# A change to a kernel

A Trainium2 kernel in Tile. Each change is traced through the code before it is run; then its result is given, and at the end why.

## The inputs

From the reference program:

~~~python
kernel_name = 'mk_gnn_ffn_d2_gnn_r32_b5c84f'
~~~

The reference program's inputs, by name, type and shape:

~~~text
x: float32 [10000, 512]
src: int32 [5000]
dst: int32 [5000]
edge_type_2: int32 [5000]
edge_weight1: float32 [5000, 1]
L0_gnn_basis1: float32 [30, 512, 512]
L0_gnn_att1: float32 [2, 30]
L0_gnn_gate_w1: float32 [2, 512, 1]
L0_gnn_root1: float32 [512, 512]
L0_gnn_bias1: float32 [512]
L0_gnn_basis2: float32 [30, 512, 512]
L0_gnn_att2: float32 [2, 30]
L0_gnn_gate_w2: float32 [2, 512, 1]
L0_gnn_root2: float32 [512, 512]
L0_gnn_bias2: float32 [512]
L0_ffn_gate_w: float32 [512, 16]
L0_ffn_w1: float32 [16, 512, 64]
L0_ffn_b1: float32 [16, 64]
L0_ffn_w2: float32 [16, 64, 512]
L0_ffn_b2: float32 [16, 512]
L0_ffn_sw1: float32 [512, 64]
L0_ffn_sb1: float32 [64]
L0_ffn_sw2: float32 [64, 512]
L0_ffn_sb2: float32 [512]
L1_gnn_eps: float32 [4]
L1_gnn_We: float32 [4, 1, 512]
L1_gnn_be: float32 [4, 512]
L1_gnn_W1: float32 [4, 512, 512]
L1_gnn_b1: float32 [4, 512]
L1_gnn_gamma: float32 [4, 512]
L1_gnn_beta: float32 [4, 512]
L1_gnn_W2: float32 [4, 512, 512]
L1_gnn_b2: float32 [4, 512]
L1_ffn_w_up: float32 [64, 512]
L1_ffn_w_down: float32 [512, 64]
~~~

## The kernel

This version passes the check below. Parts that the changes do not touch are left out, as marked.

~~~python
from contextlib import ExitStack
import concourse.bass as bass
import concourse.tile as tile
from concourse import mybir
from concourse._compat import with_exitstack
from concourse.masks import make_identity
F32 = mybir.dt.float32
BF = mybir.dt.bfloat16
I32 = mybir.dt.int32
AF = mybir.ActivationFunctionType
OP = mybir.AluOpType
AX = mybir.AxisListType
PSUM = bass.MemoryType.PSUM
P = 128
N = 10000
D = 512
KC = D // P
E = 5000
ET = 40
# ... lines 20 to 25 stand in the diff
RELATIONS = 2
BASES = 30
EXPERTS = 16
H = 64
CAP = 625
CT = (CAP + P - 1) // P
LAYERS = 4
LN_EPS = 1e-5
BN_EPS = 1e-5
Q_EPS = 1e-5
ROUND = float(3 << 22)
def block_tiles(b):
    return [(a, min(P, N - (b * 4 + a) * P)) for a in range(4) if (b * 4 + a) * P < N]
def block_parts(b):
    tiles = block_tiles(b)
    full = sum(n == P for _, n in tiles)
    return [(P, 0, full)] + [(n, a, a + 1) for a, n in tiles if n < P]
def block_cols(b):
    return min(512, N - b * 512)
@with_exitstack
def gnn_ffn_kernel(ctx: ExitStack, tc: tile.TileContext, I, out, dram):
    nc = tc.nc
    consts = ctx.enter_context(tc.tile_pool(name="consts", bufs=1))
    xn_d = dram("xn_d", [N, D])
    r1_d = dram("r1_d", [N + SPARE, D])
    x1_d = dram("x1_d", [N + SPARE, D])
# ... lines 52 to 58 stand in the diff
    make_identity(nc, ident)
    row_i = consts.tile([P, P], I32, name="row_i")
    nc.gpsimd.iota(row_i, pattern=[[1, P]], base=0, channel_multiplier=0)
    col_i = consts.tile([P, 1], I32, name="col_i")
    nc.gpsimd.iota(col_i, pattern=[[0, 1]], base=0, channel_multiplier=1)
    irow = consts.tile([P, P], F32, name="irow")
    nc.vector.tensor_copy(irow, row_i)
    irow_b = consts.tile([P, P], BF, name="irow_b")
    nc.vector.tensor_copy(irow_b, row_i)
    ip = consts.tile([P, 1], F32, name="ip")
# ... lines 69 to 76 stand in the diff
    nc.vector.memset(ones, 1.0)
    last_p = consts.tile([P, 1], F32, name="last_p")
    nc.vector.tensor_scalar(last_p, ip, float(P - 1), None, op0=OP.is_equal)
    last_sel = consts.tile([P, P], F32, name="last_sel")
    nc.vector.tensor_scalar(last_sel, ones, last_p, None, op0=OP.mult)
    eps_t = consts.tile([P, 1], F32, name="eps_t")
    nc.vector.memset(eps_t, LN_EPS)
    def clear_spare(pool, d):
        a = SPARE // P
        zero = pool.tile([P, D], F32, name="zero")
        nc.gpsimd.memset(zero, 0.0)
        nc.sync.dma_start(
            d[N:, :].rearrange("(p a) d -> p a d", a=a),
            zero[:, None, :].to_broadcast([P, a, D]),
        )
    def rows_to(sb, d, b, store=False):
        for n, a0, a1 in block_parts(b):
            r0 = (b * 4 + a0) * P
            v = d[r0 : r0 + n * (a1 - a0), :].rearrange("(a p) d -> p a d", p=n)
            s = sb[:n, a0:a1, :]
            nc.sync.dma_start(v, s) if store else nc.sync.dma_start(s, v)
    def row_broadcast(pool, d, width, name):
        t = pool.tile([P, width], F32, name=name)
        nc.sync.dma_start(t, bass.AP(tensor=d.tensor, offset=d.offset, ap=[[0, P], [1, width]]))
        return t
    def load_square(pool, d, name):
        t = pool.tile([P, KC, D], F32, name=name)
        nc.sync.dma_start(t, d.rearrange("(k p) o -> p k o", p=P))
        return t
    evac = [0]
    def copy_out(dst, src):
        evac[0] += 1
        if evac[0] % 2:
            nc.scalar.copy(dst, src)
        else:
            nc.vector.tensor_copy(dst, src)
    def layernorm(small, dst, src, tiles, parts):
        st = small.tile([P, 4, 6], F32, name="ln_st")
        mv = small.tile([P, 4, 2], F32, name="ln_mv")
        rs = small.tile([P, 4], F32, name="ln_rs")
        for a, n in tiles:
            nc.vector.bn_stats(st[:n, a, :], src[:n, a, :])
            nc.vector.bn_aggr(mv[:n, a, :], st[:n, a, :])
        for n, a0, a1 in parts:
            nc.scalar.activation(rs[:n, a0:a1], mv[:n, a0:a1, 1], AF.Sqrt, bias=eps_t[:n], scale=1.0)
            nc.vector.reciprocal(rs[:n, a0:a1], rs[:n, a0:a1])
        for a, n in tiles:
            nc.vector.tensor_scalar(
                dst[:n, a, :], src[:n, a, :], mv[:n, a, 0:1], rs[:n, a : a + 1],
                op0=OP.subtract, op1=OP.mult,
            )
    def transposed(tp, pt, src, tiles, cols, name="xT"):
        xT = tp.tile([P, KC, 512], F32, name=name)
        for k in range(KC):
            ps = pt.tile([P, 512], F32, name="ps_t")
            for a, n in tiles:
                nc.tensor.transpose(
                    ps[:, a * P : a * P + n], src[:n, a, k * P : (k + 1) * P], ident[:n, :n]
                )
            copy_out(xT[:, k, :cols], ps[:, :cols])
        return xT
    def sort_edges(tag, key_d, partner_d, attr_d, table, wk, ps, keep):
# ... lines 139 to 152 left out
        own = wk.tile([P, ET], F32, name="own")
# ... lines 154 to 167 left out
        hits = wk.tile([P, ET, P], BF, name="hits")
# ... lines 169 to 180 left out
        stores = []
# ... lines 182 to 189 left out
        srt = keep.tile([P, ET, 4], F32, name=f"srt_{tag}")
        nc.sync.dma_start(srt, table.rearrange("(t p) c -> p t c", p=P))
        key = keep.tile([P, ET], F32, name=f"key_{tag}")
        nc.vector.tensor_copy(key, srt[:, :, 0])
        gidx = keep.tile([P, ET], I32, name=f"gidx_{tag}")
        nc.vector.tensor_copy(gidx, srt[:, :, 1])
        start = keep.tile([P, ET], F32, name=f"start_{tag}")
        ps_l = ps.tile([P, ET], F32, name="ps_s")
# ... lines 198 to 206 left out
        tno = irow[:, :ET]
        later = keep.tile([P, ET], F32, name=f"later_{tag}")
        nc.vector.tensor_tensor(later, start, tno, OP.is_lt)
        before = wk.tile([P, ET], F32, name="before")
        eq = wk.tile([P, P], F32, name="eq")
        for t in range(ET):
            ps_k = ps.tile([P, P], F32, name="ps_s")
            nc.tensor.transpose(ps_k, key[:, t : t + 1].to_broadcast([P, P]), ident)
            nc.vector.scalar_tensor_tensor(
                eq, ps_k, key[:, t : t + 1], below, op0=OP.is_equal, op1=OP.mult,
                accum_out=before[:, t : t + 1],
            )
        first = wk.tile([P, ET], F32, name="first")
        w = wk.tile([P, ET], F32, name="w_se")
        nc.vector.tensor_scalar(first, before, 0.0, None, op0=OP.is_equal)
        nc.vector.tensor_tensor(w, start, tno, OP.is_ge)
        nc.vector.tensor_mul(first, first, w)
        nc.vector.tensor_scalar(w, key, float(N), None, op0=OP.is_lt)
        nc.vector.tensor_mul(first, first, w)
        spare = wk.tile([P, ET], F32, name="spare")
        nc.vector.tensor_scalar(spare, tno, float(P), ip, op0=OP.mult, op1=OP.add)
        nc.vector.tensor_scalar(spare, spare, float(N), None, op0=OP.add)
        nc.vector.tensor_sub(w, key, spare)
        nc.vector.tensor_mul(w, w, first)
        nc.vector.tensor_add(w, w, spare)
        sidx = keep.tile([P, ET], I32, name=f"sidx_{tag}")
        nc.vector.tensor_copy(sidx, w)
        both = wk.tile([ET, 2], F32, name="both")
        for i, v in enumerate((key, start)):
            ps_f = ps.tile([P, ET], F32, name="ps_s")
            nc.tensor.matmul(ps_f[:ET, :1], lhsT=v, rhs=last_p, start=True, stop=True)
            nc.vector.tensor_copy(both[:, i : i + 1], ps_f[:ET, :1])
        f = wk.tile([ET, 4], F32, name="f_se")
        nc.vector.tensor_tensor(f[:, 0:1], both[:, 1:2], ip[:ET], OP.is_equal)
        nc.vector.tensor_scalar(f[:, 1:2], both[:, 0:1], float(N), None, op0=OP.is_lt)
        nc.vector.tensor_mul(f[:, 0:1], f[:, 0:1], f[:, 1:2])
        nc.vector.tensor_scalar(f[:, 2:3], ip[:ET], float(N + EDGE_SLOTS), None, op0=OP.add)
        nc.vector.tensor_sub(f[:, 3:4], both[:, 0:1], f[:, 2:3])
        nc.vector.tensor_mul(f[:, 3:4], f[:, 3:4], f[:, 0:1])
# ... lines 246 to 252 stand in the diff
        )
    def scatter_add(dst, idx, src):
        return nc.gpsimd.indirect_dma_start(
            out=dst, out_offset=bass.IndirectOffsetOnAxis(ap=idx, axis=0), in_=src, in_offset=None,
            compute_op=OP.add,
        )
    def relation_weights(basis, att_d, pool, stream, tag):
        att = row_broadcast(pool, att_d, RELATIONS * BASES, f"att_{tag}")
        ws = [pool.tile([P, KC, D], F32, name=f"w_{tag}_{r}") for r in range(RELATIONS)]
        for b in range(BASES):
            t = stream.tile([P, KC, D], F32, name="basis")
            nc.sync.dma_start(t, basis[b].rearrange("(k p) o -> p k o", p=P))
            for r in range(RELATIONS):
                c = att[:, r * BASES + b : r * BASES + b + 1]
                if b == 0:
                    nc.vector.tensor_scalar(ws[r], t, c, None, op0=OP.mult)
                else:
                    nc.vector.scalar_tensor_tensor(ws[r], t, c, ws[r], op0=OP.mult, op1=OP.add)
        return ws
    def rgcn_edges(tag, meta, src_d, relu, ws, gate_d, dst_d):
        with ExitStack() as s:
            fix = s.enter_context(tc.tile_pool(name=f"re_fix_{tag}", bufs=1))
            wk = s.enter_context(tc.tile_pool(name=f"re_wk_{tag}", bufs=3))
            pk = s.enter_context(tc.tile_pool(name=f"re_pk_{tag}", bufs=1, space=PSUM))
            pa = s.enter_context(tc.tile_pool(name=f"re_pa_{tag}", bufs=3, space=PSUM))
            po = s.enter_context(tc.tile_pool(name=f"re_po_{tag}", bufs=2, space=PSUM))
            gate = row_broadcast(fix, gate_d, RELATIONS * D, "gate")
            of_rel = fix.tile([P, ET, RELATIONS], F32, name="of_rel")
            nc.vector.tensor_scalar(of_rel[:, :, 0], meta["attr"], 0.0, None, op0=OP.is_equal)
            nc.vector.tensor_scalar(of_rel[:, :, 1], meta["attr"], 0.0, None, op0=OP.not_equal)
            ps_f = pk.tile([RELATIONS * ET, D], F32, name="ps_f")
            stores = []
            def through_weights(aT, m):
                ps_o = po.tile([P, D], F32, name="ps_o")
# ... lines 287 to 314 left out
                ps_k = pk.tile([P, P], F32, name="ps_k")
                nc.tensor.transpose(ps_k, kt.to_broadcast([P, P]), ident)
                same = wk.tile([P, RELATIONS, P], F32, name="same")
                over = wk.tile([P, RELATIONS, ET], F32, name="over")
# ... lines 319 to 331 left out
                    ps_a = pa.tile([P, 2, RELATIONS * P], F32, name="ps_a")
# ... lines 333 to 349 left out
                ps_a = pa.tile([P, 2, RELATIONS * P], F32, name="ps_a")
# ... lines 351 to 359 left out
    def rgcn_nodes(src_d, root, bias, dst_d, pools, norm_d=None, plus_d=None):
        ld, tp, small, pt, po = pools
        for b in range(NB):
            tiles, parts, cols = block_tiles(b), block_parts(b), block_cols(b)
            x = ld.tile([P, 4, D], F32, name="x_in")
# ... lines 365 to 382 left out
                ps_o = po.tile([P, D], F32, name="ps_o")
# ... lines 384 to 392 left out
    meta_pool = ctx.enter_context(tc.tile_pool(name="meta", bufs=1))
    with ExitStack() as s:
        wpool = s.enter_context(tc.tile_pool(name="w_rel1", bufs=1))
        with ExitStack() as n:
            ld = n.enter_context(tc.tile_pool(name="ld1", bufs=2))
            tp = n.enter_context(tc.tile_pool(name="tp1", bufs=2))
            fix = n.enter_context(tc.tile_pool(name="fix1", bufs=1))
            small = n.enter_context(tc.tile_pool(name="small1", bufs=3))
            wk = n.enter_context(tc.tile_pool(name="sort1", bufs=1))
            stream = n.enter_context(tc.tile_pool(name="stream1", bufs=2))
            pt = n.enter_context(tc.tile_pool(name="pt1", bufs=3, space=PSUM))
            po = n.enter_context(tc.tile_pool(name="po1", bufs=3, space=PSUM))
            ps = n.enter_context(tc.tile_pool(name="ps1", bufs=2, space=PSUM))
            clear_spare(fix, r1_d)
            root = load_square(fix, I["L0_gnn_root1"], "root")
            bias = row_broadcast(fix, I["L0_gnn_bias1"], D, "bias")
            rgcn_nodes(I["x"], root, bias, r1_d, (ld, tp, small, pt, po), norm_d=xn_d)
            by_src = sort_edges("s", I["src"], I["dst"], I["edge_type_2"], by_src_d, wk, ps, meta_pool)
            ws = relation_weights(I["L0_gnn_basis1"], I["L0_gnn_att1"], wpool, stream, "1")
        rgcn_edges("1", by_src, xn_d, False, ws, I["L0_gnn_gate_w1"], r1_d)
    with ExitStack() as s:
        wpool = s.enter_context(tc.tile_pool(name="w_rel2", bufs=1))
        with ExitStack() as n:
            ld = n.enter_context(tc.tile_pool(name="ld2", bufs=2))
            tp = n.enter_context(tc.tile_pool(name="tp2", bufs=2))
            fix = n.enter_context(tc.tile_pool(name="fix2", bufs=1))
            small = n.enter_context(tc.tile_pool(name="small2", bufs=3))
            wk = n.enter_context(tc.tile_pool(name="sort2", bufs=1))
            stream = n.enter_context(tc.tile_pool(name="stream2", bufs=2))
            pt = n.enter_context(tc.tile_pool(name="pt2", bufs=3, space=PSUM))
            po = n.enter_context(tc.tile_pool(name="po2", bufs=3, space=PSUM))
            ps = n.enter_context(tc.tile_pool(name="ps2", bufs=2, space=PSUM))
            clear_spare(fix, x1_d)
            root = load_square(fix, I["L0_gnn_root2"], "root")
            bias = row_broadcast(fix, I["L0_gnn_bias2"], D, "bias")
# ... lines 428 to 433 stand in the diff
        prob = fx.tile([P, NT, EXPERTS], F32, name="prob")
        nc.vector.memset(prob, -1.0)
        tok = fx.tile([P, EXPERTS, CT], I32, name="tok")
        score = fx.tile([P, EXPERTS, CT], F32, name="score")
        w1 = fx.tile([P, EXPERTS, KC, H], F32, name="w1")
        w2 = fx.tile([H + 1, EXPERTS, D], F32, name="w2")
        b1 = fx.tile([H, EXPERTS], F32, name="b1")
        hs = []
        for i in range(2):
            h = fx.tile([H + 1, 5 * P], F32, name=f"hs{i}")
            nc.vector.memset(h[H : H + 1, :], 1.0)
            hs.append(h)
        with ExitStack() as n:
            fix = n.enter_context(tc.tile_pool(name="ffn_fix", bufs=1))
            ld = n.enter_context(tc.tile_pool(name="ffn_ld", bufs=2))
            tp = n.enter_context(tc.tile_pool(name="ffn_tp", bufs=2))
            small = n.enter_context(tc.tile_pool(name="ffn_small", bufs=3))
            pt = n.enter_context(tc.tile_pool(name="ffn_pt", bufs=3, space=PSUM))
            pl = n.enter_context(tc.tile_pool(name="ffn_pl", bufs=2, space=PSUM))
            ph = n.enter_context(tc.tile_pool(name="ffn_ph", bufs=1, space=PSUM))
            po = n.enter_context(tc.tile_pool(name="ffn_po", bufs=2, space=PSUM))
# ... lines 455 to 463 left out
            for b in range(NB):
                tiles, parts, cols = block_tiles(b), block_parts(b), block_cols(b)
                x = ld.tile([P, 4, D], F32, name="x_in")
# ... lines 467 to 492 left out
                ps_h = ph.tile([H, 512], F32, name="ps_h")
# ... lines 494 to 500 left out
                    ps_o = po.tile([P, D], F32, name="ps_o")
# ... lines 502 to 506 left out
        with nc.allow_non_contiguous_dma(reason="small, once"):
# ... lines 508 to 511 left out
        with ExitStack() as n:
            wk = n.enter_context(tc.tile_pool(name="top_wk", bufs=1))
            oh = n.enter_context(tc.tile_pool(name="top_oh", bufs=3))
            pc = n.enter_context(tc.tile_pool(name="top_pc", bufs=2, space=PSUM))
            pr = n.enter_context(tc.tile_pool(name="top_pr", bufs=1, space=PSUM))
# ... lines 517 to 524 left out
                ps = pc.tile([P, EXPERTS], F32, name="ps_c")
# ... lines 526 to 545 left out
            tot = wk.tile(full, F32, name="tot")
# ... lines 547 to 553 left out
                    ps = pc.tile([P, 512], F32, name="ps_c")
# ... lines 555 to 566 left out
                    ps = pc.tile([P, 512], F32, name="ps_c")
# ... lines 568 to 577 left out
            part_i = wk.tile(full, I32, name="part_i")
            lo = wk.tile(full, BF, name="lo")
            hi = wk.tile(full, BF, name="hi")
# ... lines 581 to 594 left out
            ps_t = pr.tile([P, EXPERTS, 5, CT], F32, name="ps_t")
            for t in range(NT):
                at = oh.tile([P, EXPERTS, P], BF, name="at")
# ... lines 598 to 601 left out
                of = oh.tile([P, EXPERTS, CT], BF, name="of")
# ... lines 603 to 625 left out
        with ExitStack() as n:
            tp = n.enter_context(tc.tile_pool(name="ex_tp", bufs=2))
            wk = n.enter_context(tc.tile_pool(name="ex_wk", bufs=6))
            pt = n.enter_context(tc.tile_pool(name="ex_pt", bufs=3, space=PSUM))
            ph = n.enter_context(tc.tile_pool(name="ex_ph", bufs=2, space=PSUM))
            po = n.enter_context(tc.tile_pool(name="ex_po", bufs=3, space=PSUM))
            for e in range(EXPERTS):
                chunks = [(c, min(P, CAP - c * P)) for c in range(CT)]
                xT = tp.tile([P, KC, CT * P], F32, name="xT")
                for c, n_ in chunks:
                    x = wk.tile([P, D], F32, name="x_tok")
                    gather(x[:n_], xf_d, tok[:n_, e, c : c + 1])
                    ps = pt.tile([P, KC, P], F32, name="ps_t")
# ... lines 639 to 644 left out
                for c0, c1 in ((0, 512), (512, CAP)):
                    ps_h = ph.tile([H, 512], F32, name="ps_h")
                    for k in range(KC):
                        nc.tensor.matmul(
                            ps_h[:, : c1 - c0], lhsT=w1[:, e, k, :], rhs=xT[:, k, c0:c1],
                            start=k == 0, stop=k == KC - 1,
                        )
                    nc.scalar.activation(
                        h[:H, c0:c1], ps_h[:, : c1 - c0], AF.Gelu_apprx_tanh, bias=b1[:, e : e + 1], scale=1.0
                    )
                stores = []
                for c, n_ in chunks:
                    ps_y = po.tile([P, D], F32, name="ps_y")
                    nc.tensor.matmul(
                        ps_y[:n_], lhsT=h[:, c * P : c * P + n_], rhs=w2[:, e, :], start=True, stop=True
                    )
                    y = wk.tile([P, D], F32, name="y")
                    nc.vector.tensor_scalar(y[:n_], ps_y[:n_], score[:n_, e, c : c + 1], None, op0=OP.mult)
                    st = scatter_add(x2_d, tok[:n_, e, c : c + 1], y[:n_])
                    for o in stores:
                        tc.declare_no_dep(st.ins, o.ins, reason="an expert takes a token once")
                    stores.append(st)
    gx = ctx.enter_context(tc.tile_pool(name="gine_fix", bufs=1))
    one_eps = row_broadcast(gx, I["L1_gnn_eps"], LAYERS, "one_eps")
# ... lines 669 to 684 stand in the diff
            s_ = wk.tile([P, 4], F32, name=f"s_{name}")
            mag = wk.tile([P, flat_w.shape[1]], F32, name=f"mag_{name}")
            nc.vector.memset(s_[:, 0:1], 0.0)
            nc.vector.tensor_reduce(s_[:rows, 0:1], flat_w, AX.X, OP.add, apply_absolute_value=True)
            ps_s = ps.tile([P, 1], F32, name="ps_s")
            nc.tensor.matmul(ps_s, lhsT=ones, rhs=s_[:, 0:1], start=True, stop=True)
            nc.vector.tensor_scalar(s_[:, 1:2], ps_s, 1.0 / (H * D), Q_EPS, op0=OP.mult, op1=OP.max)
            nc.vector.reciprocal(s_[:, 2:3], s_[:, 1:2])
            nc.vector.tensor_scalar(mag[:rows], flat_w, s_[:rows, 2:3], ROUND, op0=OP.mult, op1=OP.add)
            nc.vector.tensor_scalar(mag[:rows], mag[:rows], ROUND, 1.0, op0=OP.subtract, op1=OP.min)
            nc.vector.tensor_scalar(flat_w, mag[:rows], -1.0, s_[:rows, 1:2], op0=OP.max, op1=OP.mult)
        up = wk.tile([H, D], F32, name="up")
        nc.sync.dma_start(up, I["L1_ffn_w_up"])
        ternary(up, H, "up")
        down = wk.tile([P, KC, H], F32, name="down")
        nc.sync.dma_start(down, I["L1_ffn_w_down"].rearrange("(k p) h -> p k h", p=P))
        ternary(down, P, "down")
        for k in range(KC):
            ps_u = ps.tile([P, P], F32, name="ps_u")
            nc.tensor.transpose(ps_u[:, :H], up[:, k * P : (k + 1) * P], ident[:H, :H])
            nc.vector.tensor_copy(upT[:, k, :], ps_u[:, :H])
# ... lines 706 to 767 stand in the diff
        sc = small.tile([P, 6], F32, name="f_sc")
        nc.vector.bn_stats(st[:n], x[:n])
        nc.vector.bn_aggr(mv[:n], st[:n])
        nc.scalar.activation(sc[:n, 0:1], mv[:n, 1:2], AF.Sqrt, bias=eps_t[:n], scale=1.0)
        nc.vector.reciprocal(sc[:n, 0:1], sc[:n, 0:1])
        q = wk.tile([P, D], F32, name="q")
        nc.vector.tensor_scalar(
            q[:n], x[:n], mv[:n, 0:1], sc[:n, 0:1], op0=OP.subtract, op1=OP.mult
        )
        def quantize(v, s_):
            nc.vector.tensor_reduce(s_[:, 0:1], v, AX.X, OP.max, apply_absolute_value=True)
            nc.vector.tensor_scalar(s_[:, 0:1], s_[:, 0:1], Q_EPS, None, op0=OP.max)
            nc.vector.reciprocal(s_[:, 0:1], s_[:, 0:1])
            nc.vector.tensor_scalar(s_[:, 0:1], s_[:, 0:1], 127.0, None, op0=OP.mult)
            nc.vector.reciprocal(s_[:, 1:2], s_[:, 0:1])
            nc.vector.tensor_scalar(v, v, s_[:, 0:1], ROUND, op0=OP.mult, op1=OP.add)
            nc.vector.tensor_scalar(v, v, ROUND, 127.0, op0=OP.subtract, op1=OP.min)
            nc.vector.tensor_scalar(v, v, -128.0, s_[:, 1:2], op0=OP.max, op1=OP.mult)
        quantize(q[:n], sc[:n, 1:3])
        ps_q = pt.tile([P, KC, P], F32, name="ps_q")
        for k in range(KC):
            nc.tensor.transpose(ps_q[:, k, :n], q[:n, k * P : (k + 1) * P], ident[:n, :n])
        qT = wk.tile([P, KC, P], F32, name="qT")
        nc.scalar.copy(qT[:, :, :n], ps_q[:, :, :n])
        ps_h = pm.tile([P, P], F32, name="ps_m")
        for k in range(KC):
            nc.tensor.matmul(
                ps_h[:n, :H], lhsT=qT[:, k, :n], rhs=upT[:, k, :], start=k == 0, stop=k == KC - 1
            )
        h = small.tile([P, H], F32, name="h")
        nc.vector.tensor_scalar(h[:n], ps_h[:n, :H], 0.0, ROUND, op0=OP.max, op1=OP.add)
        nc.vector.tensor_scalar(h[:n], h[:n], ROUND, 127.0, op0=OP.subtract, op1=OP.min)
        quantize(h[:n], sc[:n, 3:5])
        ps_g = pm.tile([P, P], F32, name="ps_m")
        nc.tensor.transpose(ps_g[:H, :n], h[:n], ident[:n, :n])
        hT = small.tile([H, P], F32, name="hT")
        nc.scalar.copy(hT[:, :n], ps_g[:H, :n])
# ... lines 805 to 843 stand in the diff
            nc.vector.reciprocal(sm[:, :, 2], sm[:, :, 2])
# ... lines 845 to 889 stand in the diff
    import concourse.bacc as bacc
    from concourse.bass_utils import run_bass_kernel_spmd
    nc = bacc.Bacc("TRN2", target_bir_lowering=False, num_devices=1)
    arrays, args = {}, {}
    for name, a in inputs.items():
        a = np.ascontiguousarray(a)
        arrays[f"in_{name}"] = a
        args[name] = nc.dram_tensor(f"in_{name}", a.shape, mybir.dt.from_np(a.dtype), kind="ExternalInput").ap()
    out = nc.dram_tensor("out_0", _OUT[0], mybir.dt.from_np(np.dtype(_OUT[1])), kind="ExternalOutput").ap()
    def dram(name, shape):
        return nc.dram_tensor(name, shape, F32, kind="Internal").ap()
    with tile.TileContext(nc) as tc:
        gnn_ffn_kernel(tc, args, out, dram)
    r = run_bass_kernel_spmd(nc, [arrays], core_ids=[0])
    return r.results[0]["out_0"]
~~~

## The check

Each version is built for the chip and then run in the instruction-level simulator with its race detector on. The run must end, and the outputs must be finite and agree with the reference within bounds. A version can fail by a data race, a semaphore race, a deadlock, NaN or inf, wrong values, a read of memory that it has not written, or a refusal by the build. The simulator fills memory that was never written with NaN and refuses most reads of bytes that still belong to an earlier tile. Tile gives a tile its slot at its first write; tiles of one tag take their slots in the order in which the code first writes them, while other ready work may be reordered; a deadlock over slots is found when the kernel is built.

## Change 1, to the kernel above

~~~diff
--- before.py
+++ after.py
@@ -20,6 +20,7 @@
 EP = E // ET
 SENT = 16000.0
 EDGE_SLOTS = ET * P
+EB = EDGE_SLOTS // 512
 SPARE = EDGE_SLOTS + P
 NT = (N + P - 1) // P
 NB = (N + 511) // 512
@@ -52,7 +53,8 @@
     xf_d = dram("xf_d", [N, D])
     x2_d = dram("x2_d", [N, D])
     xg_d = dram("xg_d", [N, D])
-    z_d = dram("z_d", [N + SPARE, D])
+    el_d = dram("el_d", [2 * NT * P, 1])
+    pos_d = dram("pos_d", [NT * P, 1])
     by_src_d = dram("by_src_d", [EDGE_SLOTS, 4])
     by_dst_d = dram("by_dst_d", [EDGE_SLOTS, 4])
     ident = consts.tile([P, P], F32, name="ident")
@@ -69,8 +71,10 @@
     nc.vector.tensor_copy(ip, col_i)
     below = consts.tile([P, P], F32, name="below")
     nc.vector.tensor_scalar(below, irow, ip, None, op0=OP.is_lt)
+    above = consts.tile([P, P], F32, name="above")
+    nc.vector.tensor_scalar(above, irow, ip, None, op0=OP.is_gt)
     above_b = consts.tile([P, P], BF, name="above_b")
-    nc.vector.tensor_scalar(above_b, irow, ip, None, op0=OP.is_gt)
+    nc.vector.tensor_copy(above_b, above)
     ones_b = consts.tile([P, P], BF, name="ones_b")
     nc.vector.memset(ones_b, 1.0)
     ones = consts.tile([P, P], F32, name="ones")
@@ -246,7 +250,142 @@
         nc.vector.tensor_add(f[:, 3:4], f[:, 3:4], f[:, 2:3])
         fidx = keep.tile([ET, 1], I32, name=f"fidx_{tag}")
         nc.vector.tensor_copy(fidx, f[:, 3:4])
-        return dict(key=key, gidx=gidx, sidx=sidx, start=start, later=later, fidx=fidx, attr=srt[:, :, 2])
+        return dict(
+            key=key, gidx=gidx, sidx=sidx, start=start, later=later, fidx=fidx, attr=srt[:, :, 2]
+        )
+    def place_nodes(meta, wk, ps, keep):
+        key = meta["key"]
+        tno = irow[:, :ET]
+        after = wk.tile([P, ET], F32, name="before")
+        eq = wk.tile([P, P], F32, name="eq")
+        for t in range(ET):
+            ps_k = ps.tile([P, P], F32, name="ps_s")
+            nc.tensor.transpose(ps_k, key[:, t : t + 1].to_broadcast([P, P]), ident)
+            nc.vector.scalar_tensor_tensor(
+                eq, ps_k, key[:, t : t + 1], above, op0=OP.is_equal, op1=OP.mult,
+                accum_out=after[:, t : t + 1],
+            )
+        rep = wk.tile([P, ET], F32, name="rep")
+        w = wk.tile([P, ET], F32, name="w_se")
+        nc.vector.tensor_scalar(rep, after, 0.0, None, op0=OP.is_equal)
+        nc.vector.tensor_tensor(w, meta["start"], tno, OP.is_ge)
+        nc.vector.tensor_mul(rep, rep, w)
+        nc.vector.tensor_scalar(w, key, float(N), None, op0=OP.is_lt)
+        nc.vector.tensor_mul(rep, rep, w)
+        kr = keep.tile([P, ET], F32, name="keyrep")
+        nc.vector.tensor_scalar(kr, key, 1.0, None, op0=OP.add)
+        nc.vector.tensor_mul(kr, kr, rep)
+        nc.vector.tensor_scalar(kr, kr, 1.0, None, op0=OP.subtract)
+        ki = wk.tile([P, ET], I32, name="ki")
+        part_i = wk.tile([P, ET], I32, name="kpart")
+        lo = wk.tile([P, ET], BF, name="klo")
+        hi = wk.tile([P, ET], BF, name="khi")
+        nc.vector.tensor_copy(ki, key)
+        nc.vector.tensor_scalar(part_i, ki, P - 1, None, op0=OP.bitwise_and)
+        nc.vector.tensor_copy(lo, part_i)
+        nc.vector.tensor_scalar(part_i, ki, 7, None, op0=OP.logical_shift_right)
+        nc.vector.tensor_copy(hi, part_i)
+        oh_lo = wk.tile([P, ET, P], BF, name="hits")
+        nc.vector.tensor_tensor(
+            oh_lo, irow_b[:, None, :].to_broadcast([P, ET, P]), lo[:, :, None].to_broadcast([P, ET, P]),
+            OP.is_equal,
+        )
+        oh_hi = wk.tile([P, ET, NT], BF, name="oh_hi")
+        nc.vector.tensor_tensor(
+            oh_hi, irow_b[:, None, :NT].to_broadcast([P, ET, NT]),
+            hi[:, :, None].to_broadcast([P, ET, NT]), OP.is_equal,
+        )
+        ps_c = ps.tile([P, P], F32, name="ps_s")
+        for t in range(ET):
+            nc.tensor.matmul(
+                ps_c[:NT], lhsT=oh_hi[:, t, :], rhs=oh_lo[:, t, :], start=t == 0, stop=t == ET - 1
+            )
+        nid = wk.tile([P, P], F32, name="nid")
+        nc.vector.tensor_scalar(nid, ip.to_broadcast([P, P]), float(P), None, op0=OP.mult)
+        nc.vector.tensor_add(nid, nid, irow)
+        free = wk.tile([P, P], F32, name="free")
+        incl = wk.tile([P, P], F32, name="incl")
+        rk = wk.tile([P, P], F32, name="rk")
+        nc.vector.tensor_scalar(free[:NT], ps_c[:NT], 0.0, None, op0=OP.is_equal)
+        nc.vector.tensor_scalar(rk[:NT], nid[:NT], float(N), None, op0=OP.is_lt)
+        nc.vector.tensor_mul(free[:NT], free[:NT], rk[:NT])
+        nc.vector.tensor_tensor_scan(incl[:NT], ones[:NT], free[:NT], 0.0, OP.mult, OP.add)
+        tot = wk.tile([P, 1], BF, name="tot_f")
+        nc.vector.tensor_copy(tot[:NT], incl[:NT, P - 1 : P])
+        ps_o = ps.tile([P, P], F32, name="ps_s")
+        nc.tensor.matmul(ps_o[:NT, :1], lhsT=above_b[:NT, :NT], rhs=tot[:NT], start=True, stop=True)
+        off = wk.tile([P, 1], F32, name="off_f")
+        nc.vector.tensor_copy(off[:NT], ps_o[:NT, :1])
+        nc.vector.tensor_sub(rk[:NT], incl[:NT], free[:NT])
+        nc.vector.tensor_scalar(rk[:NT], rk[:NT], off[:NT], None, op0=OP.add)
+        base = wk.tile([P, P], F32, name="pos_base")
+        nc.vector.tensor_scalar(base[:NT], rk[:NT], float(EDGE_SLOTS), None, op0=OP.add)
+        nc.sync.dma_start(pos_d.rearrange("(h l) o -> h (l o)", l=P), base[:NT])
+        nc.vector.tensor_scalar(nid[:NT], nid[:NT], float(NT * P), None, op0=OP.add)
+        nc.vector.tensor_sub(rk[:NT], rk[:NT], nid[:NT])
+        nc.vector.tensor_mul(rk[:NT], rk[:NT], free[:NT])
+        nc.vector.tensor_add(rk[:NT], rk[:NT], nid[:NT])
+        ps_t = ps.tile([P, P], F32, name="ps_s")
+        nc.tensor.transpose(ps_t[:, :NT], rk[:NT], ident[:NT, :NT])
+        el_i = wk.tile([P, NT], I32, name="el_i")
+        nc.vector.tensor_copy(el_i, ps_t[:, :NT])
+        node = wk.tile([P, NT], F32, name="node_no")
+        nc.vector.tensor_scalar(node, irow[:, :NT], float(P), ip, op0=OP.mult, op1=OP.add)
+        def scatter_words(d, idx, src, n):
+            stores = []
+            for t in range(n):
+                st = nc.gpsimd.indirect_dma_start(
+                    out=d, out_offset=bass.IndirectOffsetOnAxis(ap=idx[:, t : t + 1], axis=0),
+                    in_=src[:, t : t + 1], in_offset=None,
+                )
+                for o in stores:
+                    tc.declare_no_dep(st.ins, o.ins, reason="each has a row of its own")
+                stores.append(st)
+        scatter_words(el_d, el_i, node, NT)
+        nr = wk.tile([P, ET], F32, name="nr")
+        nr_b = wk.tile([P, ET], BF, name="nr_b")
+        nc.vector.tensor_scalar(nr, rep, -1.0, 1.0, op0=OP.mult, op1=OP.add)
+        nc.vector.tensor_copy(nr_b, nr)
+        ps_n = ps.tile([P, P], F32, name="ps_s")
+        nc.tensor.matmul(ps_n[:, :ET], lhsT=ones_b, rhs=nr_b, start=True, stop=True)
+        per = wk.tile([P, ET], F32, name="per")
+        nc.vector.tensor_copy(per, ps_n[:, :ET])
+        cum = wk.tile([P, ET], F32, name="cum")
+        nc.vector.tensor_tensor_scan(cum, ones[:, :ET], per, 0.0, OP.mult, OP.add)
+        nc.vector.tensor_sub(cum, cum, per)
+        ps_m = ps.tile([P, P], F32, name="ps_s")
+        nc.tensor.matmul(ps_m[:, :ET], lhsT=above_b, rhs=nr_b, start=True, stop=True)
+        nc.vector.tensor_add(cum, cum, ps_m[:, :ET])
+        nc.vector.tensor_scalar(cum, cum, float(N - EDGE_SLOTS), None, op0=OP.add)
+        nc.vector.tensor_mul(cum, cum, nr)
+        fill_i = wk.tile([P, ET], I32, name="fill_i")
+        nc.vector.tensor_copy(fill_i, cum)
+        fill = wk.tile([P, NT], F32, name="fill")
+        for t in range(ET):
+            gather(fill[:, t : t + 1], el_d, fill_i[:, t : t + 1])
+        at = fill[:, :ET]
+        nc.vector.tensor_sub(w, key, at)
+        nc.vector.tensor_mul(w, w, rep)
+        nc.vector.tensor_add(at, at, w)
+        full = (N - EDGE_SLOTS) // P
+        rest = N - EDGE_SLOTS - full * P
+        with nc.allow_non_contiguous_dma(reason="small, once"):
+            nc.sync.dma_start(
+                fill[:, ET : ET + full], el_d[: full * P, :].rearrange("(t p) o -> p (t o)", p=P)
+            )
+            nc.sync.dma_start(fill[:rest, ET + full : NT], el_d[full * P : full * P + rest, :])
+        node_at = keep.tile([P, NT], I32, name="node_at")
+        nc.vector.tensor_copy(node_at[:, : NT - 1], fill[:, : NT - 1])
+        nc.vector.tensor_copy(node_at[:rest, NT - 1 :], fill[:rest, NT - 1 :])
+        slot = wk.tile([P, ET], F32, name="slot")
+        nc.vector.tensor_scalar(slot, tno, float(P), ip, op0=OP.mult, op1=OP.add)
+        scatter_words(pos_d, node_at, slot, ET)
+        gp = wk.tile([P, ET], F32, name="gp")
+        for t in range(ET):
+            gather(gp[:, t : t + 1], pos_d, meta["gidx"][:, t : t + 1])
+        gpos = keep.tile([P, ET], I32, name="gpos")
+        nc.vector.tensor_copy(gpos, gp)
+        return dict(meta, kr=kr, node_at=node_at, gpos=gpos)
     def gather(dst, src, idx):
         nc.gpsimd.indirect_dma_start(
             out=dst, out_offset=None, in_=src, in_offset=bass.IndirectOffsetOnAxis(ap=idx, axis=0)
@@ -428,6 +567,7 @@
             rgcn_nodes(r1_d, root, bias, x1_d, (ld, tp, small, pt, po), plus_d=I["x"])
             ws = relation_weights(I["L0_gnn_basis2"], I["L0_gnn_att2"], wpool, stream, "2")
             by_dst = sort_edges("d", I["dst"], I["src"], I["edge_weight1"].rearrange("e o -> (e o)"), by_dst_d, wk, ps, meta_pool)
+            by_dst = place_nodes(by_dst, wk, ps, meta_pool)
         rgcn_edges("2", by_src, r1_d, True, ws, I["L0_gnn_gate_w2"], x1_d)
     with ExitStack() as s:
         fx = s.enter_context(tc.tile_pool(name="moe_fix", bufs=1))
@@ -669,16 +809,15 @@
     nc.vector.tensor_scalar(one_eps, one_eps, 1.0, None, op0=OP.add)
     bn_eps = gx.tile([P, 1], F32, name="bn_eps")
     nc.vector.memset(bn_eps, BN_EPS)
-    cols4 = gx.tile([P, 3, LAYERS, KC], F32, name="cols4")
-    b1c, gac, bec = (cols4[:, i] for i in range(3))
+    cols4 = gx.tile([P, 4, LAYERS, KC], F32, name="cols4")
+    b1c, gac, bec, b2c = (cols4[:, i] for i in range(4))
     with nc.allow_non_contiguous_dma(reason="small, once"):
-        for t, n in ((b1c, "L1_gnn_b1"), (gac, "L1_gnn_gamma"), (bec, "L1_gnn_beta")):
+        for t, n in ((b1c, "L1_gnn_b1"), (gac, "L1_gnn_gamma"), (bec, "L1_gnn_beta"), (b2c, "L1_gnn_b2")):
             nc.sync.dma_start(t, I[n].rearrange("l (k p) -> p l k", p=P))
     upT = gx.tile([P, KC, H], F32, name="upT")
     downT = gx.tile([H, D], F32, name="downT")
     with ExitStack() as n:
         wk = n.enter_context(tc.tile_pool(name="q_wk", bufs=1))
-        clear_spare(wk, z_d)
         ps = n.enter_context(tc.tile_pool(name="q_ps", bufs=1, space=PSUM))
         def ternary(w, rows, name):
             flat_w = w if len(w.shape) == 2 else w.rearrange("p k h -> p (k h)")
@@ -706,62 +845,86 @@
             ps_d = ps.tile([P, P], F32, name="ps_d")
             nc.tensor.transpose(ps_d[:H, :], down[:, k, :], ident)
             nc.vector.tensor_copy(downT[:, k * P : (k + 1) * P], ps_d[:H, :])
-    with ExitStack() as n:
-        ld = n.enter_context(tc.tile_pool(name="g0_ld", bufs=3))
-        small = n.enter_context(tc.tile_pool(name="g0_small", bufs=3))
-        for b in range(NB):
-            tiles, parts = block_tiles(b), block_parts(b)
-            x = ld.tile([P, 4, D], F32, name="x_in")
-            rows_to(x, x2_d, b)
-            layernorm(small, x, x, tiles, parts)
-            rows_to(x, xg_d, b, store=True)
-            z = ld.tile([P, 4, D], F32, name="z0")
-            for n_, a0, a1 in parts:
-                nc.scalar.mul(z[:n_, a0:a1], x[:n_, a0:a1], one_eps[:n_, 0:1])
-            rows_to(z, z_d, b, store=True)
+    node_at = by_dst["node_at"]
     wl = ctx.enter_context(tc.tile_pool(name="gine_w", bufs=1))
-    def gine_edges(l):
-        with ExitStack() as s:
-            fix = s.enter_context(tc.tile_pool(name=f"ge_fix_{l}", bufs=1))
-            wk = s.enter_context(tc.tile_pool(name=f"ge_wk_{l}", bufs=4))
-            pk = s.enter_context(tc.tile_pool(name=f"ge_pk_{l}", bufs=2, space=PSUM))
-            pf = s.enter_context(tc.tile_pool(name=f"ge_pf_{l}", bufs=1, space=PSUM))
-            po = s.enter_context(tc.tile_pool(name=f"ge_po_{l}", bufs=3, space=PSUM))
-            we = row_broadcast(fix, I["L1_gnn_We"][l, 0], D, "we")
-            be = row_broadcast(fix, I["L1_gnn_be"][l], D, "be")
-            ps_f = pf.tile([ET, D], F32, name="ps_f")
-            stores = []
-            for t in range(ET):
-                kt = by_dst["key"][:, t : t + 1]
-                x = wk.tile([P, D], F32, name="x", bufs=6)
-                gather(x, xg_d, by_dst["gidx"][:, t : t + 1])
-                m = wk.tile([P, D], F32, name="m")
-                nc.vector.scalar_tensor_tensor(
-                    m, we, by_dst["attr"][:, t : t + 1], be, op0=OP.mult, op1=OP.add
-                )
-                nc.vector.tensor_add(m, m, x)
-                nc.scalar.activation(m, m, AF.Relu)
-                ps_k = pk.tile([P, P], F32, name="ps_k")
-                nc.tensor.transpose(ps_k, kt.to_broadcast([P, P]), ident)
-                same = wk.tile([P, P], F32, name="same")
-                nc.vector.tensor_scalar(same, ps_k, kt, None, op0=OP.is_equal)
-                over = wk.tile([P, ET], F32, name="over")
+    big = wl.tile([P, KC, N], F32, name="feat")
+    def block(k, b):
+        return big[:, k, b * 512 : b * 512 + block_cols(b)]
+    def gine_edge_tile(l, t, wk, px, ps_f, we, be):
+        kt = by_dst["key"][:, t : t + 1]
+        x = wk.tile([P, D], F32, name="x", bufs=4)
+        gather(x, xg_d, by_dst["gpos"][:, t : t + 1])
+        m = wk.tile([P, D], F32, name="m", bufs=2)
+        nc.vector.scalar_tensor_tensor(m, we, by_dst["attr"][:, t : t + 1], be, op0=OP.mult, op1=OP.add)
+        nc.vector.tensor_add(m, m, x)
+        nc.scalar.activation(m, m, AF.Relu)
+        ps_k = px.tile([P, P], F32, name="ps_x")
+        nc.tensor.transpose(ps_k, by_dst["kr"][:, t : t + 1].to_broadcast([P, P]), ident)
+        same = wk.tile([P, P], F32, name="same")
+        nc.vector.tensor_scalar(same, ps_k, kt, None, op0=OP.is_equal)
+        over = wk.tile([P, ET], F32, name="over")
+        nc.vector.tensor_scalar(
+            over, irow[:, :ET], by_dst["start"][:, t : t + 1], by_dst["later"][:, t : t + 1],
+            op0=OP.is_equal, op1=OP.mult,
+        )
+        ps_a = px.tile([P, KC, P], F32, name="ps_x")
+        for k in range(KC):
+            mk = m[:, k * P : (k + 1) * P]
+            nc.tensor.matmul(ps_a[:, k, :], lhsT=mk, rhs=same, start=True, stop=True)
+            nc.tensor.matmul(
+                ps_f[:, k, :], lhsT=mk, rhs=over, start=t == 0 and k == 0,
+                stop=t == ET - 1 and k == KC - 1, skip_group_check=True,
+            )
+        zt = big[:, :, t * P : (t + 1) * P]
+        nc.vector.scalar_tensor_tensor(zt, zt, one_eps[:, l : l + 1], ps_a, op0=OP.mult, op1=OP.add)
+    def gine_first(l, b, W1, pg, stats):
+        cols = block_cols(b)
+        scale = 1.0 if b < EB else one_eps[:, l : l + 1]
+        done = []
+        for fo in range(KC):
+            ps_h = pg.tile([P, 512], F32, name="ps_g")
+            for k in range(KC):
+                nc.tensor.matmul(
+                    ps_h[:, :cols], lhsT=W1[:, k, fo * P : (fo + 1) * P], rhs=block(k, b),
+                    start=k == 0, stop=k == KC - 1,
+                )
+            done.append(ps_h)
+        for fo in range(KC):
+            hb = block(fo, b)
+            nc.scalar.activation(hb, done[fo][:, :cols], AF.Identity, bias=b1c[:, l, fo : fo + 1], scale=scale)
+            nc.vector.bn_stats(stats[:, fo, b, :], hb)
+    def norm_relu(b, sm):
+        for fo in range(KC):
+            hb = block(fo, b)
+            nc.scalar.activation(hb, hb, AF.Relu, bias=sm[:, fo, 3:4], scale=sm[:, fo, 2:3])
+    def gine_second(l, b, W2, pg, px, rows):
+        tiles, cols = block_tiles(b), block_cols(b)
+        done = []
+        for fo in range(KC):
+            ps_x = pg.tile([P, 512], F32, name="ps_g")
+            for k in range(KC):
+                nc.tensor.matmul(
+                    ps_x[:, :cols], lhsT=W2[:, k, fo * P : (fo + 1) * P], rhs=block(k, b),
+                    start=k == 0, stop=k == KC - 1,
+                )
+            done.append(ps_x)
+        for fo in range(KC):
+            if fo % 2:
+                nc.scalar.activation(
+                    block(fo, b), done[fo][:, :cols], AF.Relu, bias=b2c[:, l, fo : fo + 1], scale=1.0
+                )
+            else:
                 nc.vector.tensor_scalar(
-                    over, irow[:, :ET], by_dst["start"][:, t : t + 1], by_dst["later"][:, t : t + 1],
-                    op0=OP.is_equal, op1=OP.mult,
-                )
-                nc.tensor.matmul(ps_f, lhsT=over, rhs=m, start=t == 0, stop=t == ET - 1)
-                ps_o = po.tile([P, D], F32, name="ps_o")
-                nc.tensor.matmul(ps_o, lhsT=same, rhs=m, start=True, stop=True)
-                o = wk.tile([P, D], F32, name="o")
-                nc.scalar.copy(o, ps_o)
-                st = scatter_add(z_d, by_dst["sidx"][:, t : t + 1], o)
-                for x_ in stores:
-                    tc.declare_no_dep(st.ins, x_.ins, reason="rows of other nodes")
-                stores.append(st)
-            f = fix.tile([ET, D], F32, name="f")
-            nc.vector.tensor_copy(f, ps_f)
-            scatter_add(z_d, by_dst["fidx"], f)
+                    block(fo, b), done[fo][:, :cols], b2c[:, l, fo : fo + 1], 0.0, op0=OP.add, op1=OP.max
+                )
+        x = rows.tile([P, 4, D], F32, name="x_rows")
+        for a, n in tiles:
+            ps_t = px.tile([P, D], F32, name="ps_x")
+            c0 = (b * 4 + a) * P
+            for k in range(KC):
+                nc.tensor.transpose(ps_t[:n, k * P : (k + 1) * P], big[:, k, c0 : c0 + n], ident)
+            copy_out(x[:n, a, :], ps_t[:n])
+        rows_to(x, xg_d, b, store=True)
     def feed_forward(wk, small, pt, pm, x, n):
         st = small.tile([P, 6], F32, name="f_st")
         mv = small.tile([P, 2], F32, name="f_mv")
@@ -805,39 +968,46 @@
         ps_o = pt.tile([P, D], F32, name="ps_q")
         nc.tensor.matmul(ps_o[:n], lhsT=hT[:, :n], rhs=downT, start=True, stop=True)
         nc.vector.tensor_add(x[:n], ps_o[:n], x[:n])
-    for l in range(LAYERS):
-        end = l == LAYERS - 1
-        W1 = load_square(wl, I["L1_gnn_W1"][l], "W1")
-        W2 = load_square(wl, I["L1_gnn_W2"][l], "W2")
-        gine_edges(l)
-        with ExitStack() as s:
-            hp = s.enter_context(tc.tile_pool(name=f"gh_{l}", bufs=1))
-            hT = hp.tile([P, KC, N], F32, name="hT_all")
-            stats = hp.tile([P, KC, NB, 6], F32, name="stats")
-            sm = hp.tile([P, KC, 4], F32, name="bn_sm")
-            b2 = row_broadcast(hp, I["L1_gnn_b2"][l], D, "b2")
+    stats = wl.tile([P, KC, NB, 6], F32, name="stats")
+    sm = wl.tile([P, KC, 4], F32, name="bn_sm")
+    order = list(range(EB, NB)) + list(range(EB))
+    with ExitStack() as s:
+        pg = s.enter_context(tc.tile_pool(name="pg", bufs=5, space=PSUM))
+        px = s.enter_context(tc.tile_pool(name="px", bufs=2, space=PSUM))
+        pf = s.enter_context(tc.tile_pool(name="pf", bufs=1, space=PSUM))
+        with ExitStack() as n:
+            ld = n.enter_context(tc.tile_pool(name="g0_ld", bufs=2))
+            small = n.enter_context(tc.tile_pool(name="g0_small", bufs=3))
+            for b in order:
+                tiles, parts = block_tiles(b), block_parts(b)
+                x = ld.tile([P, 4, D], F32, name="x_in")
+                for a, n_ in tiles:
+                    gather(x[:n_, a, :], x2_d, node_at[:n_, b * 4 + a : b * 4 + a + 1])
+                layernorm(small, x, x, tiles, parts)
+                rows_to(x, xg_d, b, store=True)
+                for k in range(KC):
+                    ps_t = px.tile([P, 512], F32, name="ps_x")
+                    for a, n_ in tiles:
+                        nc.tensor.transpose(
+                            ps_t[:, a * P : a * P + n_], x[:n_, a, k * P : (k + 1) * P], ident[:n_, :n_]
+                        )
+                    copy_out(block(k, b), ps_t[:, : block_cols(b)])
+        for l in range(LAYERS):
+            W1 = load_square(wl, I["L1_gnn_W1"][l], "W1")
+            W2 = load_square(wl, I["L1_gnn_W2"][l], "W2")
             with ExitStack() as n:
-                ld = n.enter_context(tc.tile_pool(name=f"gb_ld_{l}", bufs=1))
-                tp = n.enter_context(tc.tile_pool(name=f"gb_tp_{l}", bufs=1))
-                pt = n.enter_context(tc.tile_pool(name=f"gb_pt_{l}", bufs=3, space=PSUM))
-                po = n.enter_context(tc.tile_pool(name=f"gb_po_{l}", bufs=4, space=PSUM))
-                for b in range(NB):
-                    tiles, cols = block_tiles(b), block_cols(b)
-                    z = ld.tile([P, 4, D], F32, name="z_in")
-                    rows_to(z, z_d, b)
-                    zT = transposed(tp, pt, z, tiles, cols, name="zT")
-                    for fo in range(KC):
-                        ps_h = po.tile([P, 512], F32, name="ps_h")
-                        for k in range(KC):
-                            nc.tensor.matmul(
-                                ps_h[:, :cols], lhsT=W1[:, k, fo * P : (fo + 1) * P], rhs=zT[:, k, :cols],
-                                start=k == 0, stop=k == KC - 1,
-                            )
-                        hb = hT[:, fo, b * 512 : b * 512 + cols]
-                        nc.scalar.activation(
-                            hb, ps_h[:, :cols], AF.Identity, bias=b1c[:, l, fo : fo + 1], scale=1.0
-                        )
-                        nc.vector.bn_stats(stats[:, fo, b, :], hb)
+                wk = n.enter_context(tc.tile_pool(name=f"ge_wk_{l}", bufs=2))
+                we = row_broadcast(wk, I["L1_gnn_We"][l, 0], D, "we")
+                be = row_broadcast(wk, I["L1_gnn_be"][l], D, "be")
+                ps_f = pf.tile([P, KC, ET], F32, name="ps_f")
+                for i in range(EB):
+                    gine_first(l, EB + i, W1, pg, stats)
+                    for t in range(4 * i, 4 * i + 4):
+                        gine_edge_tile(l, t, wk, px, ps_f, we, be)
+                last = big[:, :, P - 1 : EDGE_SLOTS : P]
+                nc.vector.tensor_add(last, last, ps_f)
+            for b in range(EB):
+                gine_first(l, b, W1, pg, stats)
             for fo in range(KC):
                 nc.vector.bn_aggr(sm[:, fo, 0:2], stats[:, fo].rearrange("p b s -> p (b s)"))
             nc.scalar.activation(sm[:, :, 2], sm[:, :, 1], AF.Sqrt, bias=bn_eps, scale=1.0)
@@ -845,45 +1015,43 @@
             nc.vector.tensor_mul(sm[:, :, 2], sm[:, :, 2], gac[:, l, :])
             nc.vector.tensor_mul(sm[:, :, 3], sm[:, :, 0], sm[:, :, 2])
             nc.vector.tensor_sub(sm[:, :, 3], bec[:, l, :], sm[:, :, 3])
-            with ExitStack() as n:
-                wk = n.enter_context(tc.tile_pool(name=f"gc_wk_{l}", bufs=2))
-                small = n.enter_context(tc.tile_pool(name=f"gc_small_{l}", bufs=3))
-                po = n.enter_context(tc.tile_pool(name=f"gc_po_{l}", bufs=3, space=PSUM))
-                pt = n.enter_context(tc.tile_pool(name=f"gc_pt_{l}", bufs=3, space=PSUM))
-                pm = n.enter_context(tc.tile_pool(name=f"gc_pm_{l}", bufs=2, space=PSUM))
-                for b in range(NB):
-                    cols = block_cols(b)
-                    for fo in range(KC):
-                        hb = hT[:, fo, b * 512 : b * 512 + cols]
-                        nc.scalar.activation(
-                            hb, hb, AF.Relu, bias=sm[:, fo, 3:4], scale=sm[:, fo, 2:3]
-                        )
-                    for a, n_ in block_tiles(b):
-                        r0 = (b * 4 + a) * P
-                        ps_o = po.tile([P, D], F32, name="ps_o")
-                        for k in range(KC):
-                            nc.tensor.matmul(
-                                ps_o[:n_], lhsT=hT[:, k, r0 : r0 + n_], rhs=W2[:, k, :],
-                                start=k == 0, stop=k == KC - 1,
-                            )
-                        x = wk.tile([P, D], F32, name="x_new", bufs=3)
-                        nc.vector.tensor_add(x[:n_], ps_o[:n_], b2[:n_])
-                        if not end:
-                            nc.scalar.activation(x[:n_], x[:n_], AF.Relu)
-                            nc.sync.dma_start(xg_d[r0 : r0 + n_, :], x[:n_])
-                            z = wk.tile([P, D], F32, name="z_new", bufs=3)
-                            nc.gpsimd.tensor_scalar(
-                                z[:n_], x[:n_], one_eps[:n_, l + 1 : l + 2], None, op0=OP.mult
-                            )
-                            nc.sync.dma_start(z_d[r0 : r0 + n_, :], z[:n_])
-                        else:
-                            old = wk.tile([P, D], F32, name="x_old")
-                            nc.sync.dma_start(old[:n_], x2_d[r0 : r0 + n_, :])
-                            nc.vector.scalar_tensor_tensor(
-                                x[:n_], x[:n_], 0.0, old[:n_], op0=OP.max, op1=OP.add
-                            )
-                            feed_forward(wk, small, pt, pm, x, n_)
-                            nc.sync.dma_start(out[r0 : r0 + n_, :], x[:n_])
+            if l < LAYERS - 1:
+                with ExitStack() as n:
+                    rows = n.enter_context(tc.tile_pool(name=f"gr_{l}", bufs=2))
+                    for b in order:
+                        norm_relu(b, sm)
+                        gine_second(l, b, W2, pg, px, rows)
+    with ExitStack() as n:
+        wk = n.enter_context(tc.tile_pool(name="gc_wk", bufs=2))
+        small = n.enter_context(tc.tile_pool(name="gc_small", bufs=3))
+        po = n.enter_context(tc.tile_pool(name="gc_po", bufs=3, space=PSUM))
+        pt = n.enter_context(tc.tile_pool(name="gc_pt", bufs=3, space=PSUM))
+        pm = n.enter_context(tc.tile_pool(name="gc_pm", bufs=2, space=PSUM))
+        b2 = row_broadcast(wk, I["L1_gnn_b2"][LAYERS - 1], D, "b2")
+        stores = []
+        for b in range(NB):
+            norm_relu(b, sm)
+            for a, n_ in block_tiles(b):
+                i = b * 4 + a
+                at = node_at[:n_, i : i + 1]
+                ps_o = po.tile([P, D], F32, name="ps_o")
+                for k in range(KC):
+                    nc.tensor.matmul(
+                        ps_o[:n_], lhsT=big[:, k, i * P : i * P + n_], rhs=W2[:, k, :],
+                        start=k == 0, stop=k == KC - 1,
+                    )
+                old = wk.tile([P, D], F32, name="x_old")
+                gather(old[:n_], x2_d, at)
+                x = wk.tile([P, D], F32, name="x_new", bufs=3)
+                nc.vector.tensor_add(x[:n_], ps_o[:n_], b2[:n_])
+                nc.vector.scalar_tensor_tensor(x[:n_], x[:n_], 0.0, old[:n_], op0=OP.max, op1=OP.add)
+                feed_forward(wk, small, pt, pm, x, n_)
+                st = nc.gpsimd.indirect_dma_start(
+                    out=out, out_offset=bass.IndirectOffsetOnAxis(ap=at, axis=0), in_=x[:n_], in_offset=None
+                )
+                for o in stores:
+                    tc.declare_no_dep(st.ins, o.ins, reason="rows of other nodes")
+                stores.append(st)
 _OUT = ((N, D), "float32")
 def kernel(**inputs):
     import numpy as np
~~~

### Trace

1. The hunks in order.
- Constants and DRAM: `EB = 10`; `z_d` goes; `el_d` [20224,1] and `pos_d` [10112,1] come; `above` joins `consts`.
- `place_nodes`: new tiles in `sort2` (bufs=1), PSUM tag `ps_s` (2 banks), and `keyrep`, `node_at`, `gpos` in `meta`.
- The call of `place_nodes` follows `sort_edges("d", ...)`.
- `cols4` grows to four rows; `clear_spare(wk, z_d)` goes.
- `gine_edges` and the z pass go; `feat` [P,4,10000], `gine_edge_tile`, `gine_first`, `norm_relu` and `gine_second` come.
- The layer loop runs over `pg` 5, `px` 2, `pf` 1 banks; the final pass runs over `gc_wk`, `gc_small` and PSUM 3+3+2, and scatters to `out`.

2. Is every word of `el_d` written before a gather reads it? With R representatives, F = 10000 - R nodes are free, and free nodes take ranks 0..F-1. Other ids go to `nid + 10112`, at most 10111 + 10112 = 20223, the last row. Non-representative slots read `N - EDGE_SLOTS` + their rank: 4880 up to 4880 + (5120 - R) - 1 = F - 1. Representatives read row 0. As R is at most 5000, F is at least 5000, so rows 0..4879 for the tail also exist. The rows are distinct, which is what the `declare_no_dep` reason claims. Closed by `cum = cum * nr` and the 20224-row shape.

3. `pos_d`: `base` writes all 79*128 rows as 5120 + rank. Free ranks below 4880 land on 5120..9999, their real place. `scatter_words(pos_d, node_at, slot, ET)` then overwrites the 5120 nodes that sit in edge slots. The plain store and the scatters have no declared exemption between them, so Tile orders them. `gpos` is gathered afterwards.

4. Is `fill` read where unwritten? Columns 0..39 come from gathers, and 40..77 from the DMA with `full` = 38. Column 78 gets `rest` = 16 partitions. The copies read `[:, :78]` whole and `[:16, 78:]`. Block 19 has `block_tiles` = (0,128),(1,128),(2,16), so `node_at[:16, 78]` matches. Closed.

5. Representative logic. `above` counts later equal keys in the tile, so the representative is the last occurrence in the key's first tile. A key that continues has its representative at lane 127. `over` one-hots `start` for later tiles, and `last = big[:, :, 127:5120:128]` has 40 columns, matching `ps_f` [P,4,40]. `kr` is -1 on other lanes and cannot equal a key of 0 or more. Pad keys are excluded from `rep` by `key < N`. The left-out lines that compute `start` are not judged.

6. Accumulation bits. `ps_f` starts only at t=0, k=0; k=1..3 find the bits clear and overwrite, then add for later t. The PSUM page of the Trainium skill states this idiom for groups on disjoint columns of one bank. The `ps_a` groups each have one matmul, so clearing the bits loses nothing. `ps_a` is 4*128*4 = 2048 bytes, one bank; `ps_f` is 640 bytes.

7. In-place features. `gine_first` and `gine_second` hold four `pg` tiles of five before overwriting the block they read, so every matmul reads old values. No slot cycle: the fifth bank is extra and the evacuations release in order. At i=0 the first matmul block is 10, while edges touch tiles 0..3; at i=9 block 19 and tiles 36..39. Blocks below 10 use scale 1.0 after `zt` is scaled by `one_eps`; the others apply `one_eps` in the activation before the bias. Every feature gets the factor once.

8. Operand rules. `scalar_tensor_tensor(zt, zt, ..., ps_a)` and the `last` add each have one PSUM input. No GpSimd operand is in PSUM. `tensor_tensor_scan` has SBUF inputs starting at partition 0. Indices are int32 columns. BF16 operands hold counts up to 128 and values 0/1, which are exact.

9. PSUM totals: sort 3+3+2, layers 5+2+1, final 3+3+2, each exactly 8 banks, with the layer pools closed before the final ones open.

10. SBUF, bytes per partition, padded to 32. `consts`: seven tiles of 512 (`ident`, `row_i`, `irow`, `below`, `above`, `ones`, `last_sel`) = 3584, three of 256 = 768, four of 32 = 128; total 4480. `meta`: printed tiles of a tag 640 + 5*160 + 32 = 1472, twice 2944, plus 160+320+160 = 640; total 3584. `gine_fix`: 32+32+256+1024+2048 = 3392. `gine_w`: 160000 + 8192 + 8192 + 1920 + 64 = 178368. The standing total is 189824.

11. The phases above that. Initial gather: `x_in` 2*8192 + 3*160 = 16864, giving 206688. Row write-back: 16384, giving 206208. Edge pools: `x` 8192, `m` 4096, `same` 1024, `over` 320, `we` 4096, `be` 4096 = 21824, giving 211648. The SBUF page puts usable space at about 208 KiB, 212992 bytes. These three fit, the last by 1344.

12. Final pass. `gc_wk` has bufs=2: `x_old` 4096, `x_new` 6144, `q` 4096, `qT` 4096, and `b2 = row_broadcast(wk, ...)` in the same pool, 2*2048 = 4096. That is 22528. `gc_small` has bufs=3: 32+32+32+256+512 = 864, giving 2592. The sum is 25120, and 189824 + 25120 = 214944, which is 1952 bytes beyond 212992.

13. Does the passing kernel exceed that limit too? Its last layer holds `consts` 3968, `meta` 2944, `gine_fix` 3328, weights 16384, and `gh_3` 160000+1920+64+2048 = 164032. Its `gc` tags in the last layer lack `z_new`: 18432 + 2592. The total is 211680, which fits by 1312. Earlier layers carry `x_new` and `z_new` only, and are smaller. So the passing code is no evidence for a larger limit. The growth is 512+640+64 of constants and 2048 for the second `b2` slot, from 211680 to 214944.

14. Can anything standing be gone by then? `meta`, `gine_fix` and `gine_w` are entered on `ctx`, so they live to the end, and `feat`, `sm`, `W2` and `node_at` are still read. Counting only one used `b2` slot would give 212896, under by 96, but a tag shares `bufs` slots of its largest tile, so two are reserved. Any left-out `keep` tiles in `sort_edges` could only add in both versions.

15. Weighing. The placement, indices, PSUM and ordering close. The one finding is space: the final pools ask for 25120 bytes where about 23168 remain, and this is met at build before anything runs. The doubt is the exact usable size, given only as about 208 KiB, and whether the unused `b2` slot counts. The forecast is a refusal by the build for lack of SBUF space.

Verdict before the run: the build refuses it (chance of passing: 33 in 100).

### Result

The version was refused by the build.

~~~text
ValueError: Not enough space for pool "gc_small" with 2.53125 kb per partition, max_allocated=0 in MemoryType.SB. There was 0.46875 kb per partition left
  Pool allocated at kernel.py:1026
  line 1070, in kernel: gnn_ffn_kernel(tc, args, out, dram)
~~~

## Trying a fix

Steps 12 and 14 found this. `gc_small` asks 2.53125 KiB, its 2592 bytes; 0.46875 KiB, 480 bytes, is left, so 2112 are missing, 160 more than step 12 reckoned. One slot for `b2` in place of two returns 2048, leaving 64 missing, so one more pool has to shrink as well, here `gc_small`.

~~~diff
--- before.py
+++ after.py
@@ -1023,10 +1023,11 @@
                         gine_second(l, b, W2, pg, px, rows)
     with ExitStack() as n:
+        fix = n.enter_context(tc.tile_pool(name="gc_fix", bufs=1))
         wk = n.enter_context(tc.tile_pool(name="gc_wk", bufs=2))
-        small = n.enter_context(tc.tile_pool(name="gc_small", bufs=3))
+        small = n.enter_context(tc.tile_pool(name="gc_small", bufs=2))
         po = n.enter_context(tc.tile_pool(name="gc_po", bufs=3, space=PSUM))
         pt = n.enter_context(tc.tile_pool(name="gc_pt", bufs=3, space=PSUM))
         pm = n.enter_context(tc.tile_pool(name="gc_pm", bufs=2, space=PSUM))
-        b2 = row_broadcast(wk, I["L1_gnn_b2"][LAYERS - 1], D, "b2")
+        b2 = row_broadcast(fix, I["L1_gnn_b2"][LAYERS - 1], D, "b2")
         stores = []
         for b in range(NB):
~~~

With `b2` held once, 480 + 2048 = 2528 bytes remain for `gc_small`, which at two slots asks 1728, so 800 are spare. Each call of `feed_forward` takes one tile of each small tag and finishes with it there, so two slots make no cycle. PSUM stays at 3+3+2 banks. The remaining risk is a fault in the placement, the word scatters or the in-place features that the refusal hid; the trace closed these. Chance of passing: 82 in 100.

The patched version passed the check.

The run confirms that both edits together fit and that the outputs agree; neither was tested alone, and the patched version was not run on a chip. The patch cures the fault for the check and keeps the whole change. It gives up the third slot of `gc_small`. The same slip stands in the edge pools, where `we` and `be`, written once a layer, hold two slots each; they fit.

## Why change 1 failed

The rule, from the language's slot rule and borne out by the runs: a pool reserves its `bufs` slots for every tag, or the tile's own `bufs` where one is given (as `x_new` does), even for a tile written once. The kernel before the change was protected because `b2` lay in the `bufs=1` pool `gh_{l}`, and `above`, `keyrep`, `node_at`, `gpos` and the fourth row of `cols4` did not exist. By the printed tiles the limit comes to 212832 bytes, 160 below the SBUF page's figure of about 208 KiB; left-out tiles or a reserve would likely explain that.

On a chip. The build refuses this version, so no program exists and nothing reaches a chip.

The trace in hindsight. Step 12 decided it, with the right pool size for `gc_small`. The limit was taken as 212992; on the same counts it is 212832. So these are false: step 11 "the last by 1344" (1184), step 12 "1952 bytes beyond" (2112), step 13 "fits by 1312" (1152), step 14 "under by 96" (64 over), step 15 "about 23168 remain" (23008). Step 15's doubt about the `b2` slot is settled: two were reserved, since otherwise the move to `gc_fix` would have saved nothing, and the 864 bytes from `gc_small` alone would not cover the shortage. The left-out lines of `sort_edges` were unseen. The refusal came before the lines of steps 2 to 9 were run; the patched version then ran them and passed.

To carry over. When a change makes a large tile and its weights live to the end of a kernel, add up every open pool in each pass from there on, the last one included, and count `bufs` slots for each tag, including a constant that is written once, such as `b2` in a `bufs=2` pool.
